# A change to a kernel

A Trainium2 kernel in raw Bass. Each change is traced through the code before it is run; then its result is given, and at the end why.

## The inputs

The reference program's inputs, by name, type and shape:

~~~text
x: float32 [8, 256, 1024]
ctx_4096: float32 [8, 256, 1024]
mask_1x1xSxS2_bk0: bool [1, 1, 256, 256]
g_xattn: float32 [1]
g_ffn: float32 [1]
L0_xattn_Wq: float32 [1024, 4096]
L0_xattn_Wk: float32 [1024, 1024]
L0_xattn_Wv: float32 [1024, 1024]
L0_xattn_Wo: float32 [4096, 1024]
L0_ffn_W_base: float32 [1024, 1024]
L0_ffn_b_base: float32 [1024]
L0_ffn_W_gate: float32 [8, 1024]
L0_ffn_W_thr: float32 [1, 1024]
L0_ffn_b_thr: float32 [1]
L0_ffn_A: float32 [8, 16, 1024]
L0_ffn_B: float32 [8, 1024, 16]
~~~

## The kernel

This version passes the check below. Parts that the changes do not touch are left out, as marked.

~~~python
import concourse.bass as bass
from concourse import mybir
from contextlib import ExitStack
F32 = mybir.dt.float32
F32R = mybir.dt.float32r
F16 = mybir.dt.float16
U8 = mybir.dt.uint8
ALU = mybir.AluOpType
ACT = mybir.ActivationFunctionType
AX = mybir.AxisListType.X
P = 128
NB, S, D = 8, 256, 1024
HQ, HK, DH = 32, 8, 128
GQ = HQ // HK
ROWS = NB * S
PAIR = 2 * S
NP = ROWS // PAIR
TP = PAIR // P
DC = D // P
E, R = 8, 16
# ... lines 21 to 26 stand in the diff
WS = 64.0
QS = 4.0
# ... lines 29 to 32 left out
BS = 8.0
PAIRS_PER_HALF = 2
NIT = 2 * HK
# ... lines 36 to 41 stand in the diff
        return
    eng.wait_ge(sem, value)
def build(nc, x, ctx, mask, g_xattn, g_ffn, wq, wk, wv, wo, w_base, b_base, w_gate, w_thr, b_thr, a_dn, b_up,
          tables, out):
    x_rows = x.rearrange("b s d -> (b s) d")
    ctx_rows = ctx.rearrange("b s d -> (b s) d")
    out_rows = out.rearrange("b s d -> (b s) d")
    mask_rows = mask.rearrange("a b t s -> (a b t) s").rearrange("(k p) s -> p k s", p=P)
    k_scr = nc.dram_tensor("k_scr", (HK, NP, P, 2 * PAIR), F16, kind="Internal").ap()
    v_scr = nc.dram_tensor("v_scr", (HK, NP, P, TP * 2 * DH), F16, kind="Internal").ap()
    xn_scr = nc.dram_tensor("xn_scr", (NP, P, 2 * DC * PAIR), F16, kind="Internal").ap()
    x1_scr = nc.dram_tensor("x1_scr", (ROWS, D), F32, kind="Internal").ap()
    with ExitStack() as whole:
        def sem(name):
            return whole.enter_context(nc.semaphore(name))
        def sb(stack, name, shape, dt):
            return stack.enter_context(nc.sbuf_tensor(name, shape, dt))
        bank = [whole.enter_context(nc.psum_tensor(f"bank{i}", [P, 512], F32)) for i in range(8)]
        tab = sb(whole, "tab", [P, 2 * S + P], F32)
        cos_k, sin_k, ident = tab[:, 0:S], tab[:, S:2 * S], tab[:, 2 * S:2 * S + P]
# ... lines 62 to 64 left out
        gates = sb(whole, "gates", [P, 8], F32)
# ... lines 66 to 72 left out
        ctx_raw = sb(ph1, "ctx_raw", [P, TP, D], F32)
        x_raw = sb(ph1, "x_raw", [P, TP, D], F32)
        wv_hi = sb(ph1, "wv_hi", [P, DC, D], F16)
        wv_lo = sb(ph1, "wv_lo", [P, DC, D], F16)
        ct_hi = sb(ph1, "ct_hi", [P, DC, PAIR], F16)
        ct_lo = sb(ph1, "ct_lo", [P, DC, PAIR], F16)
        xst = sb(ph1, "xst", [P, 2, DC, PAIR], F16)
        NST1 = 3
        wst1 = sb(ph1, "wst1", [P, NST1, D], F32)
        kst = sb(ph1, "kst", [P, 2, 2, PAIR], F16)
        vst = sb(ph1, "vst", [P, HK, TP, 2, DH], F16)
        ka = sb(ph1, "ka", [P, 2, PAIR], F32)
        kb = sb(ph1, "kb", [P, PAIR], F32)
        stats = sb(ph1, "stats", [P, TP, 12], F32)
        mv = sb(ph1, "mv", [P, TP, 16], F32)
        mask_u8 = sb(ph1, "mask_u8", [P, 2, S], U8)
# ... lines 89 to 114 left out
        ph3 = ExitStack()
        wb_raw = sb(ph3, "wb_raw", [P, DC, D], F32)
        sb(ph3, "gap_wo_even", [P, 2, GQ, D], F16)
        bias_row = sb(ph3, "bias_row", [P, D], F32)
        b_raw = sb(ph3, "b_raw", [P, DC, E, R], F32)
        gsm = sb(ph3, "gsm", [P, 2, 64], F32)
        hw = sb(ph3, "hw", [P, E * R], F32)
        hwt = sb(ph3, "hwt", [P, 2, P], F16)
        stats3 = sb(ph3, "stats3", [P, 2, 12], F32)
# ... lines 124 to 139 stand in the diff
        a_raw, gt_raw = wst2[:, 0, :], wst2[:, 1, :]
# ... lines 141 to 143 left out
        tab_in = sem("tab_in")
        mask_in = sem("mask_in")
        g_in = sem("g_in")
        setup_dve = sem("setup_dve")
        ones_set = sem("ones_set")
        mask_tr = sem("mask_tr")
        tanh_g = sem("tanh_g")
        ctx_in = [sem(f"ctx_in{t}") for t in range(TP)]
        x_in = [sem(f"x_in{t}") for t in range(TP)]
# ... lines 153 to 158 left out
        tr_done = sem("tr_done")
        tr_hi = sem("tr_hi")
        tr_lo = sem("tr_lo")
# ... lines 162 to 169 left out
        v_lo = sem("v_lo")
        ln1_stat = sem("ln1_stat")
        ln1_rstd = sem("ln1_rstd")
        ln1 = sem("ln1")
        mhalf_set = sem("mhalf_set")
        k_out = [sem("k_out0"), sem("k_out1")]
        v_out = sem("v_out")
# ... lines 177 to 183 left out
        y_out = [sem("y_out0"), sem("y_out1")]
        q_done = sem("q_done")
        q_a = sem("q_a")
        q_read = sem("q_read")
# ... lines 188 to 191 left out
        tanh_done = sem("tanh_done")
# ... lines 193 to 198 left out
        den_read = sem("den_read")
# ... lines 200 to 207 left out
        y_done = [sem("y_done0"), sem("y_done1")]
        y_added = [sem("y_added0"), sem("y_added1")]
        wb_in = [sem("wb_in0"), sem("wb_in1")]
        bup_in = sem("bup_in")
        g3_in = sem("g3_in")
        b3_in = sem("b3_in")
        x1_in = [sem(f"x1_in{t}") for t in range(NX)]
        tr3_done = sem("tr3_done")
        tr3_hi = sem("tr3_hi")
        tr3_lo = sem("tr3_lo")
# ... lines 218 to 220 left out
        ln3 = sem("ln3")
# ... lines 222 to 231 left out
        ffn_done = sem("ffn_done")
# ... lines 233 to 281 stand in the diff
                    if n - NST1 < 8:
                        sp.wait_ge(wk_lo_set, n - NST1 + 1)
                    else:
                        sp.wait_ge(wv_lo_set, n - NST1 - 8 + 1)
                if n < 8:
                    src, c = wk[:, n * DH:(n + 1) * DH], DC
                else:
# ... lines 289 to 295 stand in the diff
                sp.wait_ge(k_lo, q * HK + g + 1)
                sp.dma_start(k_scr[g, q, :, :], kst[:, g % 2, :, :].rearrange("p a t -> p (a t)")
                             ).then_inc(k_out[g % 2], 16)
            def store_xn(q, more):
                sp.wait_ge(tr_lo, after_bank(q, more, "x", 7))
# ... lines 301 to 314 left out
            def pair_io(q, more_ctx):
                for g in range(HK):
                    store_k(q, g)
                    if isinstance(q, int) and q == 0 and g < TP:
                        load_first(g)
                for t in range(TP):
                    if t == TP - 1:
                        for r in range(TP):
                            sp.wait_ge(tr_done, after_bank(q, True, "x", 7))
                            sp.dma_start(x_raw[:, r, :], x_rows[bass.ds(q * PAIR + PAIR + r * P, P), :]
                                         ).then_inc(x_in[r], 16)
                    if more_ctx:
                        sp.wait_ge(tr_done, after_bank(q, True, "ctx", 2 * t + 1))
                        sp.dma_start(ctx_raw[:, t, :], ctx_rows[bass.ds(q * PAIR + 2 * PAIR + t * P, P), :]
# ... lines 329 to 345 stand in the diff
                if j < 4:
                    src = wq[2 * j * P:(2 * j + 2) * P, bass.ds(g * GQ * DH, GQ * DH)].rearrange(
                        "(c p) n -> p c n", p=P)
                    dst = wst2[:, j % 2, :].rearrange("p (c n) -> p c n", c=2)
                else:
# ... lines 351 to 356 stand in the diff
                sp.dma_start(vt[:, b, :, :, :].rearrange("p t a d -> p (t a d)"), v_scr[g, q, :, :]
                             ).then_inc(kv_in[b], 16)
            def load_xn(b, half):
                sp.dma_start(xn[:, b, :, :, :].rearrange("p a c t -> p (a c t)"),
                             xn_scr[half * PAIRS_PER_HALF + b, :, :]).then_inc(xn_in[b], 16)
# ... lines 362 to 366 left out
            def store_y(b, half):
                sp.dma_start(y_rows(x1_scr, b, half), y[:, b, :, :]).then_inc(y_out[b], 16)
            sp.wait_ge(k_done, HK * NP)
# ... lines 370 to 377 stand in the diff
            sp.wait_ge(tr_done, NTR1)
            for k in range(2):
                sp.wait_ge(k_out[k], 16 * HK * NP // 2)
# ... lines 381 to 434 left out
            with sp.Fori(HK + 1, NIT - 1) as it:
                loads(it, 1, it - HK)
            loads(NIT - 1, 1, HK - 1, last=True)
# ... lines 438 to 445 stand in the diff
            sp.dma_start(a_raw, a_dn.rearrange("e r d -> (e r) d")).then_inc(g3_in, 16)
            sp.dma_start(gt_raw[0:E, :], w_gate).then_inc(g3_in, 16)
# ... lines 448 to 480 stand in the diff
        def _(pool):
            nc.gpsimd.memset(mhalf[:, :], -0.5).then_inc(mhalf_set, 1)
            pool.wait_ge(mhalf_set, 1)
            def inverse_std(stat, rstd, n, m):
                pool.wait_ge(stat, 8 * n + 8)
                nc.gpsimd.tensor_tensor(m[:, 3:4], m[:, 2:3], mhalf[:, :], ALU.pow).then_inc(rstd, 1)
            def wv_low(n):
                f, j = divmod(n - 8, 4)
                w = wst1[:, n % NST1, :]
                cols = (slice(None), slice(2 * j, 2 * j + 2), slice(f * 512, (f + 1) * 512))
                pool.wait_ge(wv_hi_set, n - 7)
                nc.gpsimd.tensor_scalar(w, w, WS, 1.0, ALU.mult, ALU.mult).then_inc(wv_scaled, 1)
# ... lines 493 to 503 stand in the diff
                                            ).then_inc(k_lo, 1)
                    if isinstance(q, int) and q == 0:
# ... lines 506 to 514 stand in the diff
                    pool.wait_ge(exp_done, 2 * s + b + 1)
# ... lines 516 to 539 left out
            for u in range(NX):
                biased(NT - NX + u, u)
                if u < NX - 2:
# ... lines 543 to 559 stand in the diff
                if n < 8:
                    dst, c, done = wk_hi[:, :, n * DH:(n + 1) * DH], DC, wk_hi_set
                else:
# ... lines 563 to 570 stand in the diff
                    at_least(act, q_done, 8 * it if not isinstance(it, int) or it > 0 else 0)
                    dst = wq_s[par][:, 0, 2 * j:2 * j + 2, :].rearrange("p c n -> p (c n)")
# ... lines 573 to 580 left out
            def pair(q, more):
                for g in range(HK):
                    act.wait_ge(k_roped, HK * q + g + 1)
                    at_least(act, k_out[g % 2], 16 * (4 * q + g // 2))
                    nc.scalar.activation(kst[:, g % 2, 0, :], ka[:, g % 2, :], ACT.Copy).then_inc(k_hi, 1)
                    if isinstance(q, int) and q == 0:
# ... lines 587 to 593 stand in the diff
                            continue
# ... lines 595 to 604 stand in the diff
                        split_piece(v, v, 0, 0)
                    t, f = divmod(v, 2)
# ... lines 607 to 658 left out
            o_high(NSTEP - 1, PAIRS_PER_HALF - 1, GQ - 1)
            def bank3_hi(n, dst, src, scale=1.0):
# ... lines 661 to 674 stand in the diff
                    xt_high(i + 1, 1 - par)
                act.wait_ge(gmax, i + 1)
                nc.scalar.activation(gsm[:, par, 0:E], bank[6][:, E * R:E * R + E], ACT.Exp,
                                     bias=gsm[:, par, 9:10], scale=1.0 / WS).then_inc(gexp, 1)
# ... lines 679 to 691 left out
        def _(dve):
            setup = [0]
            def link(ins):
                setup[0] += 1
                ins.then_inc(setup_dve, 1)
# ... lines 697 to 718 stand in the diff
                if j < 4:
                    hi, lo = (wq_s[par][:, k, 2 * j:2 * j + 2, :].rearrange("p c n -> p (c n)") for k in range(2))
# ... lines 721 to 741 left out
            def statistics(stat, n, src, st, m):
                for k in range(2):
                    i = nc.vector.bn_stats(st[:, 6 * k:6 * k + 6], src[:, 512 * k:512 * k + 512])
                i.then_inc(stat, 1)
                groups = st.rearrange("p (g k) -> p g k", k=3)
                dve.wait_ge(stat, 8 * n + 1)
                nc.vector.tensor_reduce(m[:, 1:2], groups[:, :, 1], AX, ALU.add).then_inc(stat, 1)
                dve.wait_ge(stat, 8 * n + 2)
                nc.vector.tensor_scalar(m[:, 0:1], m[:, 1:2], 0.25, None, ALU.mult).then_inc(stat, 1)
                dve.wait_ge(stat, 8 * n + 3)
                nc.vector.tensor_scalar(m[:, 4:8], groups[:, :, 1], m[:, 0:1], None, ALU.subtract).then_inc(stat, 1)
                dve.wait_ge(stat, 8 * n + 4)
                nc.vector.scalar_tensor_tensor(m[:, 8:12], m[:, 4:8], D / 4.0, m[:, 4:8], ALU.mult, ALU.mult
                                               ).then_inc(stat, 1)
                dve.wait_ge(stat, 8 * n + 5)
                nc.vector.tensor_tensor(m[:, 12:16], m[:, 8:12], groups[:, :, 2], ALU.add).then_inc(stat, 1)
                dve.wait_ge(stat, 8 * n + 6)
                nc.vector.tensor_reduce(m[:, 1:2], m[:, 12:16], AX, ALU.add).then_inc(stat, 1)
                dve.wait_ge(stat, 8 * n + 7)
                nc.vector.tensor_scalar(m[:, 2:3], m[:, 1:2], 1.0 / D, EPS, ALU.mult, ALU.add).then_inc(stat, 1)
# ... lines 762 to 774 stand in the diff
                half = [P // 2, 2, S]
                lo, hi = slice(0, P // 2), slice(P // 2, P)
                nc.vector.tensor_tensor(ra[:, :].rearrange(two, b=2), src[:, :].rearrange(two, b=2),
# ... lines 778 to 794 left out
                q_low(0)
# ... lines 796 to 802 stand in the diff
                    rope(bank[2 + g % 2], ka[:, g % 2, :], kb, cos_k, sin_k, kr_a, kr_read, k_roped, n)
                    if isinstance(q, int) and q == 0:
                        for m in first_pieces(g):
# ... lines 806 to 822 stand in the diff
                        split_piece(v, v, 0)
                    t, f = divmod(v, 2)
                    dve.wait_ge(v_hi, 2 * TP * q + v + 1)
# ... lines 826 to 831 stand in the diff
                pair(q, True)
            pair(NP - 1, False)
# ... lines 834 to 881 left out
            steps(0, 0, first=True)
            with dve.Fori(0, NIT // 2 - 1) as j:
                steps(2 * j + 1, 1)
# ... lines 885 to 892 stand in the diff
            def bank3_lo(n, dst, hi, src, scale=1.0):
                dve.wait_ge(tr3_hi, n + 1)
                nc.vector.scalar_tensor_tensor(dst, src, scale, hi, ALU.mult, ALU.subtract).then_inc(tr3_lo, 1)
            banks = list(weight_banks())
            def banks_beside(k):
# ... lines 898 to 922 stand in the diff
                    cols = slice(512 * f, 512 * f + 512)
                    nc.vector.scalar_tensor_tensor(out_t[:, par, cols], bank[2 * par + f][:, :], gates[:, 5:6],
                                                   x1t[:, slot, cols], ALU.mult, ALU.add).then_inc(out_set, 1)
            def tile(i, u, first=False, more=1):
# ... lines 927 to 951 left out
                nc.vector.tensor_tensor(hw[:, :].rearrange("p (e r) -> p e r", e=E),
                                        bank[6][:, 0:E * R].rearrange("p (e r) -> p e r", e=E),
# ... lines 954 to 960 stand in the diff
            def sum_chain(dve, G, i):
# ... lines 962 to 979 left out
        def _(pe):
            mm = nc.tensor.matmul
            def three(dst, st_hi, st_lo, mv_hi, mv_lo, start, stop):
                mm(dst, st_hi, mv_hi, start=start, stop=False)
                mm(dst, st_hi, mv_lo, start=False, stop=False)
                return mm(dst, st_lo, mv_hi, start=False, stop=stop)
            def transpose4(done, dst, srcs):
                for k, src in enumerate(srcs):
# ... lines 988 to 1002 stand in the diff
                                                mask_f[:, k, c * P:(c + 1) * P], ident)
# ... lines 1004 to 1007 left out
            def q_part(n, qbank, par, b, h, part):
                if part == 0:
                    at_least(pe, q_read, n - 1)
                cols = slice(h * DH, (h + 1) * DH)
                for c in range(4 * part, 4 * part + 4):
                    i = three(bank[qbank][:, :], wq_s[par][:, 0, c, cols], wq_s[par][:, 1, c, cols],
                              xn[:, b, 0, c, :], xn[:, b, 1, c, :], c == 0, c == DC - 1)
                if part == 1:
                    i.then_inc(q_done, 1)
# ... lines 1017 to 1022 left out
            def pair(q, more):
                for g in range(HK):
                    if isinstance(q, int) and q == 0:
                        pe.wait_ge(wk_lo_set, g + 1)
                    if g == 0:
                        pe.wait_ge(tr_lo, DC + 16 * q)
                    at_least(pe, kr_read, HK * q + max(g - 1, 0))
                    for c in range(DC):
                        w = slice(g * DH, (g + 1) * DH)
# ... lines 1032 to 1038 stand in the diff
                    for k, (slot, kind, m) in transposes(more):
# ... lines 1040 to 1052 stand in the diff
                    if v < 2:
                        pe.wait_ge(wv_lo_set, 4 + 4 * v)
# ... lines 1055 to 1065 left out
            def av(p, pb):
                at_least(pe, o_lo, p)
                for b in range(2):
                    pe.wait_ge(p_hi, 2 * p + b + 1)
                    pe.wait_ge(p_lo, 2 * p + b + 1)
                    for k in range(2):
                        t = 2 * b + k
# ... lines 1073 to 1089 stand in the diff
                    b_now, h = divmod(u, GQ)
                    lagged = not (first and u < GQ)
                    ends = last and u == SPI - 1
# ... lines 1093 to 1107 left out
                    if not ends:
                        if nu == 0:
                            pe.wait_ge(w_lo, 8 * it + 8 + 4)
# ... lines 1111 to 1119 stand in the diff
                        if h == 0:
# ... lines 1121 to 1175 stand in the diff
                pe.wait_ge(tr3_lo, NTR3W + 2 * i + 2)
                at_least(pe, hw_set, i)
# ... lines 1178 to 1217 left out
def kernel(**inputs):
# ... lines 1219 to 1223 left out
    def give(name, a):
        arrays[name] = a
        args.append(nc.dram_tensor(name, a.shape, mybir.dt.from_np(a.dtype), kind="ExternalInput").ap())
# ... lines 1227 to 1233 left out
~~~

## The check

Each version is built for the chip and then run in the instruction-level simulator with its race detector on. The run must end, and the outputs must be finite and agree with the reference within bounds. A version can fail by a data race, a semaphore race, a deadlock, NaN or inf, wrong values, a read of memory that it has not written, or a refusal by the build. The simulator fills memory that was never written with NaN and refuses most reads of bytes that still belong to an earlier tile.

## Change 1, to the kernel above

~~~diff
--- before.py
+++ after.py
@@ -21,6 +21,7 @@
 NG = E + 1
 HGW = E * R + NG
 NT = ROWS // P
+GROUPS = (2, 0, 1, 3)
 EPS = 1e-5
 ATTN_MULT = 0.08838834764831845
 MAX_ATTN = 30.0
@@ -36,6 +37,8 @@
 SPI = PAIRS_PER_HALF * GQ
 NSTEP = NIT * SPI
 FIRST_Q = 2 * TP - 1
+FIRST_W1 = 3
+FIRST_XT = 6
 LAG = GQ
 def at_least(eng, sem, value):
     if isinstance(value, int) and value <= 0:
@@ -124,16 +127,16 @@
         mv3 = sb(ph3, "mv3", [P, 2, 16], F32)
         thr_bias = sb(ph3, "thr_bias", [P, 8], F32)
         sb(ph3, "gap_small", [P, 1600], F32)
-        NX = 4
-        x1t = sb(ph3, "x1t", [P, NX, D], F32)
-        out_t = sb(ph3, "out_t", [P, 2, D], F32)
-        sb(ph3, "gap_y", [P, 2, D], F32)
+        NX = TP
+        x1t = y[:, 0, :, :]
+        sb(ph3, "gap_y", [P, PAIRS_PER_HALF, TP, D], F32)
         ag_hi = sb(ph3, "ag_hi", [P, DC, HGW + 1], F16)
         ag_lo = sb(ph3, "ag_lo", [P, DC, HGW + 1], F16)
         bt_hi = sb(ph3, "bt_hi", [P, D], F16)
         bt_lo = sb(ph3, "bt_lo", [P, D], F16)
         sb(ph3, "gap_e", [P, 1968], F32)
-        sb(ph3, "gap_wo_odd", [P, 2, GQ, D], F16)
+        out_t = sb(ph3, "out_t", [P, 2, D], F32)
+        sb(ph3, "gap_wo_odd", [P, 2, D], F32)
         xn2 = sb(ph3, "xn2", [P, 2, D], F32)
         xt_hi = sb(ph3, "xt_hi", [P, 2, DC, P], F16)
         xt_lo = sb(ph3, "xt_lo", [P, 2, DC, P], F16)
@@ -233,49 +236,43 @@
         out_set = sem("out_set")
         out_out = [sem("out_out0"), sem("out_out1")]
         NTR1 = 2 * DC * NP
+        TR_BANKS = (0, 1, 6, 7)
         def transposes(more):
             order = []
             for v in range(2 * TP):
                 if more and v >= 2:
                     order.append((v, "ctx", v - 2))
-                order.append((v if more else v // 2, "x", v))
+                beside = range(3 * (v - 5), min(3 * (v - 4), DC)) if more else range(2 * v, min(2 * v + 2, DC))
+                order += [(v, "x", m) for m in beside if m >= 0]
             if more:
                 order += [(2 * TP, "ctx", 6), (2 * TP, "ctx", 7)]
             return list(enumerate(order))
         def first_pieces(g):
             return [range(3, 5), range(5, 7), range(7, 9), range(9, 11), range(11, 13), range(13, 14), range(14, 15),
                     range(15, 16)][g]
-        def norm_slots(q):
-            first = isinstance(q, int) and q == 0
-            return [(3 + t if first else 2 * t, t) for t in range(TP)]
         def after_bank(q, more, kind, which):
             return DC + 16 * q + 1 + [k for k, (_, a, b) in transposes(more) if (a, b) == (kind, which)][0]
         NTR3W = 2 * DC + DC + 2
+        W_BANKS = (2, 3, 0, 1)
         def weight_banks():
             n = 0
             for f in range(2):
                 for c in range(DC):
                     yield (n, wb_hi[:, c, f * 512:(f + 1) * 512], wb_lo[:, c, f * 512:(f + 1) * 512],
-                           bank[n % 2][:, :], WS)
+                           bank[W_BANKS[n % 4]][:, :], WS)
                     n += 1
             for c in range(DC):
-                yield n, ag_hi[:, c, 0:HGW], ag_lo[:, c, 0:HGW], bank[n % 2][:, 0:HGW], WS
+                yield n, ag_hi[:, c, 0:HGW], ag_lo[:, c, 0:HGW], bank[W_BANKS[n % 4]][:, 0:HGW], WS
                 n += 1
             for f in range(2):
                 yield (n, bt_hi[:, f * 512:(f + 1) * 512], bt_lo[:, f * 512:(f + 1) * 512],
-                       bank[n % 2][:, :], BS)
+                       bank[W_BANKS[n % 4]][:, :], BS)
                 n += 1
         def beside(k):
-            return range(3 * k + 3, min(3 * k + 6, NTR3W))
+            return range(4 * k + 4, min(4 * k + 8, NTR3W))
         block = whole.enter_context(nc.Block())
         @block.sync
         def _(sp):
-            sp.dma_start(tab[:, :], tables).then_inc(tab_in, 16)
-            for t in range(TP):
-                sp.dma_start(ctx_raw[:, t, :], ctx_rows[t * P:(t + 1) * P, :]).then_inc(ctx_in[t], 16)
-            sp.dma_start(mask_u8[:, :, :], mask_rows).then_inc(mask_in, 16)
-            sp.dma_start(gates[:, 0:1], g_xattn.partition_broadcast(P)).then_inc(g_in, 16)
-            sp.dma_start(gates[:, 1:2], g_ffn.partition_broadcast(P)).then_inc(g_in, 16)
             def load_w(n):
                 f, j = divmod(n % 8, 4)
                 if n >= NST1:
@@ -289,7 +286,19 @@
                     src, c = wv[2 * j * P:(2 * j + 2) * P, f * 512:(f + 1) * 512], 2
                 sp.dma_start(wst1[:, n % NST1, :].rearrange("p (c n) -> p c n", c=c),
                              src.rearrange("(c p) n -> p c n", p=P)).then_inc(wst1_in[n % NST1], 16)
-            for n in range(8):
+            sp.dma_start(tab[:, :], tables).then_inc(tab_in, 16)
+            def load_ctx(tiles):
+                for t in tiles:
+                    sp.dma_start(ctx_raw[:, t, :], ctx_rows[t * P:(t + 1) * P, :]).then_inc(ctx_in[t], 16)
+            load_ctx(range(2))
+            load_w(0)
+            load_ctx(range(2, TP))
+            load_w(1)
+            load_w(2)
+            sp.dma_start(mask_u8[:, :, :], mask_rows).then_inc(mask_in, 16)
+            sp.dma_start(gates[:, 0:1], g_xattn.partition_broadcast(P)).then_inc(g_in, 16)
+            sp.dma_start(gates[:, 1:2], g_ffn.partition_broadcast(P)).then_inc(g_in, 16)
+            for n in range(3, 8):
                 load_w(n)
             def store_k(q, g):
                 sp.wait_ge(k_hi, q * HK + g + 1)
@@ -329,17 +338,6 @@
                                      ).then_inc(ctx_in[t], 16)
                 store_xn(q, True)
                 store_v(q)
-            pair_io(0, True)
-            with sp.Fori(1, NP - 2) as q:
-                pair_io(q, True)
-            pair_io(NP - 2, False)
-            for g in range(HK):
-                store_k(NP - 1, g)
-            sp.wait_ge(v_out, 16 * (NP - 1))
-            def store_v_tile(t):
-                sp.wait_ge(v_lo, (NP - 1) * 2 * TP + 2 * (t + 1))
-                sp.dma_start(v_scr[:, NP - 1, :, t * 2 * DH:(t + 1) * 2 * DH].rearrange("g p n -> p g n"),
-                             vst[:, :, t, :, :].rearrange("p g a d -> p g (a d)")).then_inc(v_out, 16)
             def load_piece(n_first, n, g):
                 j = n_first
                 at_least(sp, w_lo, n - 1)
@@ -351,6 +349,19 @@
                     src = wo[bass.ds(g * GQ * DH + (j - 4) * DH, P), :]
                     dst = wst2[:, j % 2, :]
                 sp.dma_start(dst, src).then_inc(wst2_in[j % 2], 16)
+            pair_io(0, True)
+            with sp.Fori(1, NP - 2) as q:
+                pair_io(q, True)
+            pair_io(NP - 2, False)
+            for g in range(HK):
+                if g >= HK - 2:
+                    load_piece(g - HK + 2, g - HK + 2, 0)
+                store_k(NP - 1, g)
+            sp.wait_ge(v_out, 16 * (NP - 1))
+            def store_v_tile(t):
+                sp.wait_ge(v_lo, (NP - 1) * 2 * TP + 2 * (t + 1))
+                sp.dma_start(v_scr[:, NP - 1, :, t * 2 * DH:(t + 1) * 2 * DH].rearrange("g p n -> p g n"),
+                             vst[:, :, t, :, :].rearrange("p g a d -> p g (a d)")).then_inc(v_out, 16)
             def load_kv(b, g, half):
                 q = half * PAIRS_PER_HALF + b
                 sp.dma_start(kt[:, b, :, :].rearrange("p a t -> p (a t)"), k_scr[g, q, :, :]).then_inc(kv_in[b], 16)
@@ -370,8 +381,7 @@
             sp.wait_ge(xn_out, 32)
             for b in range(PAIRS_PER_HALF):
                 load_xn(b, 0)
-                for j in range(2 * b, 2 * b + 2):
-                    load_piece(j, j, 0)
+                load_piece(2 + b, 2 + b, 0)
             store_v_tile(0)
             load_piece(4, 4, 0)
             store_xn(NP - 1, False)
@@ -438,8 +448,6 @@
             def load_base(f):
                 for o in range(4 * f, 4 * f + 4):
                     sp.dma_start(wb_raw[:, o, :], w_base[o * P:(o + 1) * P, :]).then_inc(wb_in[f], 16)
-            def load_x1(i, slot):
-                sp.dma_start(x1t[:, slot, :], x1_scr[bass.ds(i * P, P), :]).then_inc(x1_in[slot], 16)
             sp.wait_ge(w_lo, 8 * NIT)
             sp.wait_ge(q_done, NSTEP - GQ)
             load_base(0)
@@ -448,33 +456,26 @@
             sp.dma_start(gt_raw[E:NG, :], w_thr).then_inc(g3_in, 16)
             sp.wait_ge(q_done, NSTEP)
             load_base(1)
-            for k in range(2):
-                sp.wait_ge(y_added[k], NSTEP - LAG)
-            store_y(0, 1)
             sp.wait_ge(av_done, NSTEP)
             b_by_o = b_up.rearrange("e (k p) r -> k p e r", p=P)
             for o in range(DC):
                 sp.dma_start(b_raw[:, o, :, :], b_by_o[o, :, :, :]).then_inc(bup_in, 16)
             sp.dma_start(bias_row[:, :], b_base.partition_broadcast(P)).then_inc(b3_in, 16)
             sp.dma_start(thr_bias[:, 0:1], b_thr.partition_broadcast(P)).then_inc(b3_in, 16)
-            sp.wait_ge(y_out[0], 32)
-            for i in range(NX):
-                load_x1(i, i)
             for k in range(2):
                 sp.wait_ge(y_added[k], NSTEP)
             store_y(1, 1)
-            sp.wait_ge(y_out[1], 32)
-            def rows_io(i, u, more):
-                if more:
-                    sp.wait_ge(out_set, 2 * i + 2)
-                    load_x1(i + NX, u)
+            def rows_io(i, u, row, next_row):
                 sp.wait_ge(out_set, 2 * i + 2)
-                sp.dma_start(out_rows[bass.ds(i * P, P), :], out_t[:, u % 2, :]).then_inc(out_out[u % 2], 16)
-            with sp.Fori(0, NT // NX - 1) as j:
+                if next_row is not None:
+                    sp.dma_start(x1t[:, u, :], x1_scr[next_row * P:(next_row + 1) * P, :]).then_inc(x1_in[u], 16)
+                sp.dma_start(out_rows[row * P:(row + 1) * P, :], out_t[:, u % 2, :]).then_inc(out_out[u % 2], 16)
+            for k, group in enumerate(GROUPS):
+                if k == len(GROUPS) - 2:
+                    sp.wait_ge(y_out[1], 32)
                 for u in range(NX):
-                    rows_io(j * NX + u, u, True)
-            for u in range(NX):
-                rows_io(NT - NX + u, u, False)
+                    rows_io(k * NX + u, u, group * NX + u,
+                            GROUPS[k + 1] * NX + u if k + 1 < len(GROUPS) else None)
             for k in range(2):
                 sp.wait_ge(out_out[k], 16 * NT // 2)
         @block.gpsimd
@@ -493,11 +494,10 @@
                 pool.wait_ge(wv_scaled, n - 7)
                 nc.gpsimd.tensor_tensor(wv_lo[cols], w.rearrange("p (c n) -> p c n", c=2), wv_hi[cols], ALU.subtract
                                         ).then_inc(wv_lo_set, 1)
-            def pair(q):
+            def pair(q, more):
                 for g in range(HK):
-                    for slot, t in norm_slots(q):
-                        if slot == g:
-                            inverse_std(ln1_stat, ln1_rstd, TP * q + t, mv[:, t, :])
+                    if not more and g % 2 == 0:
+                        inverse_std(ln1_stat, ln1_rstd, TP * q + g // 2, mv[:, g // 2, :])
                     pool.wait_ge(k_hi, HK * q + g + 1)
                     at_least(pool, k_out[g % 2], 16 * (4 * q + g // 2))
                     nc.gpsimd.tensor_tensor(kst[:, g % 2, 1, :], ka[:, g % 2, :], kst[:, g % 2, 0, :], ALU.subtract
@@ -506,9 +506,13 @@
                         for n in first_pieces(g):
                             if n >= 8:
                                 wv_low(n)
-            pair(0)
-            with pool.Fori(1, NP) as q:
-                pair(q)
+                if more:
+                    for t in range(TP):
+                        inverse_std(ln1_stat, ln1_rstd, TP * q + t, mv[:, t, :])
+            pair(0, True)
+            with pool.Fori(1, NP - 1) as q:
+                pair(q, True)
+            pair(NP - 1, False)
             pool.wait_ge(setup_dve, 11)
             def step(s):
                 for b in range(2):
@@ -543,17 +547,12 @@
                     inverse_std(ln3_stat, ln3_rstd, NT - NX + u + 2, mv3[:, u % 2, :])
         @block.scalar
         def _(act):
-            act.wait_ge(g_in, 32)
-            nc.scalar.activation(gates[:, 2:4], gates[:, 0:2], ACT.Tanh).then_inc(tanh_g, 1)
-            def bank_hi(n, par, dst):
-                act.wait_ge(tr_done, n + 1)
-                src = bank[par][:, :]
+            def bank_hi(first, n, dst):
+                act.wait_ge(tr_done, first + n + 1)
+                src = bank[TR_BANKS[n % 4]][:, :]
                 if len(dst.shape) == 3:
                     src = src.rearrange("p (a b) -> p a b", a=dst.shape[1])
                 nc.scalar.activation(dst, src, ACT.Copy).then_inc(tr_hi, 1)
-            for m in range(DC):
-                t, f = divmod(m, 2)
-                bank_hi(m, m % 2, ct_hi[:, 4 * f:4 * f + 4, t * P:(t + 1) * P])
             def split_w1(n):
                 f, j = divmod(n % 8, 4)
                 act.wait_ge(wst1_in[n % NST1], 16 * (n // NST1 + 1))
@@ -563,8 +562,15 @@
                     dst, c, done = wv_hi[:, 2 * j:2 * j + 2, f * 512:(f + 1) * 512], 2, wv_hi_set
                 nc.scalar.activation(dst, wst1[:, n % NST1, :].rearrange("p (c n) -> p c n", c=c),
                                      ACT.Copy, scale=WS).then_inc(done, 1)
-            for n in range(NST1):
+            for m in range(DC):
+                t, f = divmod(m, 2)
+                bank_hi(0, m, ct_hi[:, 4 * f:4 * f + 4, t * P:(t + 1) * P])
+                if m == FIRST_W1:
+                    split_w1(0)
+            for n in range(1, NST1):
                 split_w1(n)
+            act.wait_ge(g_in, 32)
+            nc.scalar.activation(gates[:, 2:4], gates[:, 0:2], ACT.Tanh).then_inc(tanh_g, 1)
             def split_piece(n, j, par, it):
                 act.wait_ge(wst2_in[j % 2], 16 * (n // 2 + 1))
                 if j < 4:
@@ -587,7 +593,7 @@
                         for n in first_pieces(g):
                             split_w1(n)
                 for v in range(2 * TP + 1):
-                    if not more and v == FIRST_Q + 1:
+                    if not more and v == FIRST_Q:
                         q_high(0)
                     for k, (slot, kind, m) in transposes(more):
                         if slot != v:
@@ -595,10 +601,10 @@
                         t, f = divmod(m, 2)
                         if kind == "ctx":
                             act.wait_ge(v_done, 2 * TP * q + 2 * (t + 1))
-                            bank_hi(DC + 16 * q + k, k % 2, ct_hi[:, 4 * f:4 * f + 4, t * P:(t + 1) * P])
+                            bank_hi(DC + 16 * q, k, ct_hi[:, 4 * f:4 * f + 4, t * P:(t + 1) * P])
                         else:
                             at_least(act, xn_out, 16 * q)
-                            bank_hi(DC + 16 * q + k, k % 2, xst[:, 0, m, :])
+                            bank_hi(DC + 16 * q, k, xst[:, 0, m, :])
                     if v == 2 * TP:
                         continue
                     if not more:
@@ -661,14 +667,14 @@
                 act.wait_ge(tr3_done, n + 1)
                 nc.scalar.activation(dst, src, ACT.Copy, scale=scale).then_inc(tr3_hi, 1)
             act.wait_ge(q_done, NSTEP)
-            for n, dst, _, src, scale in weight_banks():
-                bank3_hi(n, dst, src, scale)
             def xt_high(i, par):
                 for f in range(2):
                     at_least(act, hg_done, i - 1)
                     at_least(act, ffn_done, 2 * i - 2)
                     bank3_hi(NTR3W + 2 * i + f, xt_hi[:, par, 4 * f:4 * f + 4, :],
                              bank[4 + f][:, :].rearrange("p (c t) -> p c t", c=4))
+            for n, dst, _, src, scale in weight_banks():
+                bank3_hi(n, dst, src, scale)
             xt_high(0, 0)
             def tile(i, par, more):
                 if more:
@@ -697,22 +703,24 @@
                 dve.wait_ge(setup_dve, setup[0])
             link(nc.vector.memset(ones_w[:, :], 1.0))
             nc.vector.tensor_scalar(ones_r[:, :], ones_w[:, :], 1.0 / PS, None, ALU.mult).then_inc(ones_set, 1)
-            def bank_lo(n, par, dst, hi):
-                dve.wait_ge(tr_hi, n + 1)
-                src = bank[par][:, :]
+            def bank_lo(first, n, dst, hi):
+                dve.wait_ge(tr_hi, first + n + 1)
+                src = bank[TR_BANKS[n % 4]][:, :]
                 if len(dst.shape) == 3:
                     src = src.rearrange("p (a b) -> p a b", a=dst.shape[1])
                 nc.vector.tensor_tensor(dst, src, hi, ALU.subtract).then_inc(tr_lo, 1)
-            for m in range(DC):
-                t, f = divmod(m, 2)
-                cols = (slice(None), slice(4 * f, 4 * f + 4), slice(t * P, (t + 1) * P))
-                bank_lo(m, m % 2, ct_lo[cols], ct_hi[cols])
             def wk_low(n):
                 dve.wait_ge(wk_hi_set, n + 1)
                 cols = (slice(None), slice(None), slice(n * DH, (n + 1) * DH))
                 nc.vector.scalar_tensor_tensor(wk_lo[cols], wst1[:, n % NST1, :].rearrange("p (c n) -> p c n", c=DC),
                                                WS, wk_hi[cols], ALU.mult, ALU.subtract).then_inc(wk_lo_set, 1)
-            for n in range(NST1):
+            for m in range(DC):
+                t, f = divmod(m, 2)
+                cols = (slice(None), slice(4 * f, 4 * f + 4), slice(t * P, (t + 1) * P))
+                bank_lo(0, m, ct_lo[cols], ct_hi[cols])
+                if m == FIRST_W1:
+                    wk_low(0)
+            for n in range(1, NST1):
                 wk_low(n)
             def split_piece(n, j, par):
                 dve.wait_ge(w_hi, n + 1)
@@ -762,13 +770,11 @@
             def normalise(rstd, done, n, src, dst, m):
                 dve.wait_ge(rstd, n + 1)
                 nc.vector.tensor_scalar(dst, src, m[:, 0:1], m[:, 3:4], ALU.subtract, ALU.mult).then_inc(done, 1)
-            def norm_x(q, g):
-                for slot, t in norm_slots(q):
-                    if slot == g:
-                        dve.wait_ge(x_in[t], 16 * (q + 1))
-                        statistics(ln1_stat, TP * q + t, x_raw[:, t, :], stats[:, t, :], mv[:, t, :])
-                    if slot == g - 1:
-                        normalise(ln1_rstd, ln1, TP * q + t, x_raw[:, t, :], x_raw[:, t, :], mv[:, t, :])
+            def x_statistics(q, t):
+                dve.wait_ge(x_in[t], 16 * (q + 1))
+                statistics(ln1_stat, TP * q + t, x_raw[:, t, :], stats[:, t, :], mv[:, t, :])
+            def x_normalise(q, t):
+                normalise(ln1_rstd, ln1, TP * q + t, x_raw[:, t, :], x_raw[:, t, :], mv[:, t, :])
             def rope(src, ra, rb, cos, sin, a_set, b_set, summed, n):
                 two = "p (b t) -> p b t"
                 wide = [P, 2, S]
@@ -796,7 +802,11 @@
             def pair(q, more):
                 for g in range(HK):
                     n = HK * q + g
-                    norm_x(q, g)
+                    if not more:
+                        if g % 2 == 0:
+                            x_statistics(q, g // 2)
+                        else:
+                            x_normalise(q, g // 2)
                     dve.wait_ge(k_done, n + 1)
                     at_least(dve, k_lo, HK * q + g - 1)
                     at_least(dve, k_roped, n)
@@ -806,17 +816,19 @@
                             if m < 8:
                                 wk_low(m)
                 for v in range(2 * TP + 1):
-                    if not more and v == FIRST_Q + 1:
+                    if not more and v == FIRST_Q:
                         first_q()
+                    if more and v < TP:
+                        x_statistics(q, v)
                     for k, (slot, kind, m) in transposes(more):
                         if slot != v:
                             continue
                         t, f = divmod(m, 2)
                         cols = (slice(None), slice(4 * f, 4 * f + 4), slice(t * P, (t + 1) * P))
                         if kind == "ctx":
-                            bank_lo(DC + 16 * q + k, k % 2, ct_lo[cols], ct_hi[cols])
+                            bank_lo(DC + 16 * q, k, ct_lo[cols], ct_hi[cols])
                         else:
-                            bank_lo(DC + 16 * q + k, k % 2, xst[:, 1, m, :], xst[:, 0, m, :])
+                            bank_lo(DC + 16 * q, k, xst[:, 1, m, :], xst[:, 0, m, :])
                     if v == 2 * TP:
                         continue
                     if not more:
@@ -826,6 +838,8 @@
                     nc.vector.scalar_tensor_tensor(
                         vst[:, 4 * f:4 * f + 4, t, 1, :], bank[4 + v % 2][:, :].rearrange("p (g d) -> p g d", g=4),
                         VS / WS, vst[:, 4 * f:4 * f + 4, t, 0, :], ALU.mult, ALU.subtract).then_inc(v_lo, 1)
+                    if more and v < TP:
+                        x_normalise(q, v)
             pair(0, True)
             masks_and_gates()
             with dve.Fori(1, NP - 1) as q:
@@ -885,8 +899,9 @@
                 steps(2 * j + 2, 0)
             steps(NIT - 1, 1, last=True)
             o_low(NSTEP - 1, PAIRS_PER_HALF - 1, GQ - 1)
-            def norm_tile(i, slot, par):
-                dve.wait_ge(x1_in[slot], 16 * (i // NX + 1))
+            def norm_tile(i, slot, par, x1_loads=0):
+                if not (isinstance(i, int) and i < NX):
+                    dve.wait_ge(x1_in[slot], 16 * x1_loads)
                 at_least(dve, tr3_done, NTR3W + 2 * (i - 1) if not (isinstance(i, int) and i < 2) else 0)
                 statistics(ln3_stat, i, x1t[:, slot, :], stats3[:, par, :], mv3[:, par, :])
                 normalise(ln3_rstd, ln3, i, x1t[:, slot, :], xn2[:, par, :], mv3[:, par, :])
@@ -898,25 +913,27 @@
                 for i in beside(k):
                     n, hi, lo, src, scale = banks[i]
                     bank3_lo(n, lo, hi, src, scale)
+            def xt_low(i, par):
+                for f in range(2):
+                    bank3_lo(NTR3W + 2 * i + f, xt_lo[:, par, 4 * f:4 * f + 4, :], xt_hi[:, par, 4 * f:4 * f + 4, :],
+                             bank[4 + f][:, :].rearrange("p (c t) -> p c t", c=4))
             banks_beside(-1)
+            for k in range(2):
+                dve.wait_ge(y_added[k], NSTEP - LAG)
             for t in range(TP):
                 for k in range(2):
                     add_y(NSTEP + t, PAIRS_PER_HALF - 1, t, k, 1)
                     banks_beside(2 * t + k)
-                if t >= 2:
-                    norm_tile(t - 2, t - 2, t - 2)
+                    if 2 * t + k == FIRST_XT:
+                        xt_low(0, 0)
+                if t < 2:
+                    norm_tile(t, t, t)
             dve.wait_ge(b3_in, 32)
             nc.vector.tensor_scalar(bias_row[:, :], bias_row[:, :], gates[:, 3:4], None, ALU.mult
                                     ).then_inc(bias_set, 1)
             nc.vector.tensor_scalar(thr_bias[:, 1:2], thr_bias[:, 0:1], 0.5, None, ALU.mult).then_inc(bias_set, 1)
-            def xt_low(i, par):
-                for f in range(2):
-                    bank3_lo(NTR3W + 2 * i + f, xt_lo[:, par, 4 * f:4 * f + 4, :], xt_hi[:, par, 4 * f:4 * f + 4, :],
-                             bank[4 + f][:, :].rearrange("p (c t) -> p c t", c=4))
-            xt_low(0, 0)
             def output(i, slot, par):
                 at_least(dve, out_out[par], 16 * (i // 2))
-                dve.wait_ge(y_out[1], 32)
                 dve.wait_ge(x1_biased, i + 1)
                 for f in range(2):
                     dve.wait_ge(ffn_done, 2 * i + f + 1)
@@ -954,7 +971,7 @@
                                         G[:, 40:48].unsqueeze(2).broadcast_to([P, E, R]), ALU.mult
                                         ).then_inc(hw_set, 1)
                 if more >= 2:
-                    norm_tile(i + 2, (u + 2) % NX, par)
+                    norm_tile(i + 2, (u + 2) % NX, par, (i + 2) // NX)
                 dve.wait_ge(hwt_hi, i + 1)
                 nc.vector.tensor_tensor(hwt[:, 1, :], bank[7][:, 0:P], hwt[:, 0, :], ALU.subtract
                                         ).then_inc(hwt_lo, 1)
@@ -988,15 +1005,16 @@
                     i = nc.tensor.transpose(dst[:, k * P:(k + 1) * P], src, ident)
                 i.then_inc(done, 1)
             pe.wait_ge(tab_in, 16)
-            def ctx_bank(n, par, t, f):
-                at_least(pe, tr_lo, n - 1)
-                transpose4(tr_done, bank[par], [ctx_raw[:, t, (4 * f + k) * P:(4 * f + k + 1) * P] for k in range(4)])
+            def ctx_bank(first, n, t, f):
+                at_least(pe, tr_lo, first + n - 3)
+                transpose4(tr_done, bank[TR_BANKS[n % 4]], [ctx_raw[:, t, (4 * f + k) * P:(4 * f + k + 1) * P] for k in range(4)])
             for m in range(DC):
                 t, f = divmod(m, 2)
                 pe.wait_ge(ctx_in[t], 16)
-                ctx_bank(m, m % 2, t, f)
+                ctx_bank(0, m, t, f)
             def mask_banks():
                 pe.wait_ge(setup_dve, 10)
+                pe.wait_ge(tr_lo, DC + 16)
                 for c in range(2):
                     for k in range(2):
                         i = nc.tensor.transpose(bank[6][:, c * S + k * P:c * S + (k + 1) * P],
@@ -1032,7 +1050,8 @@
                         i = three(bank[2 + g % 2][:, :], wk_hi[:, c, w], wk_lo[:, c, w], ct_hi[:, c, :],
                                   ct_lo[:, c, :], c == 0, c == DC - 1)
                     i.then_inc(k_done, 1)
-                pe.wait_ge(ln1, TP * (q + 1))
+                if not (isinstance(q, int) and q == 0):
+                    pe.wait_ge(setup_dve, 13)
                 for v in range(2 * TP + 1):
                     if not more and v == FIRST_Q:
                         first_q()
@@ -1040,13 +1059,13 @@
                         if slot != v:
                             continue
                         t, f = divmod(m, 2)
-                        n = DC + 16 * q + k
                         if kind == "ctx":
                             pe.wait_ge(ctx_in[t], 16 * (q + 2))
-                            ctx_bank(n, k % 2, t, f)
+                            ctx_bank(DC + 16 * q, k, t, f)
                         else:
-                            pe.wait_ge(tr_lo, n - 1)
-                            transpose4(tr_done, bank[k % 2], [x_raw[:, t, m * P:(m + 1) * P] for t in range(TP)])
+                            pe.wait_ge(tr_lo, DC + 16 * q + k - 3)
+                            pe.wait_ge(ln1, TP * (q + 1))
+                            transpose4(tr_done, bank[TR_BANKS[k % 4]], [x_raw[:, t, m * P:(m + 1) * P] for t in range(TP)])
                     if v == 2 * TP:
                         continue
                     t, f = divmod(v, 2)
@@ -1073,17 +1092,40 @@
                         i = three(bank[5][:, b * S:(b + 1) * S], vt[:, pb, t, 0, :], vt[:, pb, t, 1, :],
                                   w_s[:, 0, b, k, :], w_s[:, 1, b, k, :], k == 0, k == 1)
                 i.then_inc(av_done, 1)
-            def wo_part(s, ob, par, t, k):
-                at_least(pe, y_added[k], s - LAG)
+            def wo_part(s, ob, par, t, k, heads=range(GQ)):
+                if heads[0] == 0:
+                    at_least(pe, y_added[k], s - LAG)
                 rows, cols = slice(t * P, (t + 1) * P), slice(512 * k, 512 * k + 512)
-                for h in range(GQ):
+                for h in heads:
                     i = three(bank[6 + k][:, :], o_s[:, ob, h, 0, rows], o_s[:, ob, h, 1, rows],
                               wo_s[par][:, 0, h, cols], wo_s[par][:, 1, h, cols], h == 0, h == GQ - 1)
-                i.then_inc(y_done[k], 1)
+                if heads[-1] == GQ - 1:
+                    i.then_inc(y_done[k], 1)
             pe.wait_ge(tr_lo, NTR1)
-            pe.wait_ge(v_lo, 2 * TP * NP)
-            pe.wait_ge(setup_dve, 13)
-            pe.wait_ge(ones_set, 1)
+            def banks_beside(j):
+                for n in beside(j):
+                    if n == 0:
+                        pe.wait_ge(q_read, NSTEP)
+                    if n == 2:
+                        pe.wait_ge(tanh_done, 2 * NSTEP)
+                    at_least(pe, tr3_lo, n - 3)
+                    b = bank[W_BANKS[n % 4]]
+                    if n < 2 * DC:
+                        f, c = divmod(n, DC)
+                        if c == 0:
+                            pe.wait_ge(wb_in[f], 16 * 4)
+                        transpose4(tr3_done, b, [wb_raw[:, 4 * f + k, c * P:(c + 1) * P] for k in range(4)])
+                    elif n < 3 * DC:
+                        c = n - 2 * DC
+                        pe.wait_ge(g3_in, 16 * 3)
+                        nc.tensor.transpose(b[:, 0:P], a_raw[:, c * P:(c + 1) * P], ident)
+                        nc.tensor.transpose(b[:, P:HGW], gt_raw[0:NG, c * P:(c + 1) * P], ident[0:NG, 0:NG]
+                                            ).then_inc(tr3_done, 1)
+                    else:
+                        f = n - 3 * DC
+                        pe.wait_ge(bup_in, 16 * DC)
+                        transpose4(tr3_done, b,
+                                   [b_raw[:, 4 * f + k, :, :].rearrange("p e r -> p (e r)") for k in range(4)])
             def steps(it, par, first=False, last=False):
                 for u in range(SPI):
                     s = SPI * it + u
@@ -1111,9 +1153,11 @@
                         if nh == 0:
                             pe.wait_ge(xn_in[nb], 16 * (1 + ((it + 1) // HK if nu == 0 else it // HK)))
                         q_part(s + 1, 2 + nu % 2, npar, nb, nh, 0)
+                    if not lagged:
+                        q_part(s + 1, 2 + nu % 2, npar, nb, nh, 1)
                     if not (first and u == 0):
                         av(s - 1, ((u - 1) % SPI) // GQ)
-                    if not ends:
+                    if lagged and not ends:
                         q_part(s + 1, 2 + nu % 2, npar, nb, nh, 1)
                     wpar = par if b_now == 1 else 1 - par
                     if lagged:
@@ -1121,55 +1165,39 @@
                             pe.wait_ge(w_lo, 8 * (it + 1) if b_now == 1 else 8 * it)
                             pe.wait_ge(o_lo, s)
                         wo_part(s, 1 - b_now, wpar, h, 0)
+                        wo_part(s, 1 - b_now, wpar, h, 1, range(1))
+                    if first and u == 0:
+                        pe.wait_ge(v_lo, 2 * TP * NP)
+                        pe.wait_ge(ones_set, 1)
+                    if ends:
+                        banks_beside(-1)
                     at_least(pe, den_read, s)
                     pe.wait_ge(esum_lo, s + 1)
                     for k in range(2):
                         i = mm(bank[4][:, :], ones_r[:, :], esum_r[:, k, :], start=k == 0, stop=k == 1)
                     i.then_inc(den_done, 1)
                     if lagged:
-                        wo_part(s, 1 - b_now, wpar, h, 1)
+                        wo_part(s, 1 - b_now, wpar, h, 1, range(1, GQ))
             steps(0, 0, first=True)
             with pe.Fori(0, NIT // 2 - 1) as j:
                 steps(2 * j + 1, 1)
                 steps(2 * j + 2, 0)
             steps(NIT - 1, 1, last=True)
             av(NSTEP - 1, PAIRS_PER_HALF - 1)
-            def free3(n):
-                at_least(pe, tr3_lo, n - 1)
-            def banks_beside(j):
-                for n in beside(j):
-                    free3(n)
-                    b = bank[n % 2]
-                    if n < 2 * DC:
-                        f, c = divmod(n, DC)
-                        if c == 0:
-                            pe.wait_ge(wb_in[f], 16 * 4)
-                        transpose4(tr3_done, b, [wb_raw[:, 4 * f + k, c * P:(c + 1) * P] for k in range(4)])
-                    elif n < 3 * DC:
-                        c = n - 2 * DC
-                        pe.wait_ge(g3_in, 16 * 3)
-                        nc.tensor.transpose(b[:, 0:P], a_raw[:, c * P:(c + 1) * P], ident)
-                        nc.tensor.transpose(b[:, P:HGW], gt_raw[0:NG, c * P:(c + 1) * P], ident[0:NG, 0:NG]
-                                            ).then_inc(tr3_done, 1)
-                    else:
-                        f = n - 3 * DC
-                        pe.wait_ge(bup_in, 16 * DC)
-                        transpose4(tr3_done, b,
-                                   [b_raw[:, 4 * f + k, :, :].rearrange("p e r -> p (e r)") for k in range(4)])
-            pe.wait_ge(tanh_done, 2 * NSTEP)
-            banks_beside(-1)
+            def xt_banks(i, par):
+                pe.wait_ge(ln3, i + 1)
+                at_least(pe, tr3_lo, NTR3W + 2 * i if not (isinstance(i, int) and i == 0) else 0)
+                for f in range(2):
+                    transpose4(tr3_done, bank[4 + f], [xn2[:, par, (4 * f + k) * P:(4 * f + k + 1) * P]
+                                                       for k in range(4)])
             pe.wait_ge(o_lo, NSTEP)
             for t in range(TP):
                 for k in range(2):
                     wo_part(NSTEP + t, PAIRS_PER_HALF - 1, 1, t, k)
                     banks_beside(2 * t + k)
-            def xt_banks(i, par):
-                pe.wait_ge(ln3, i + 1)
-                for f in range(2):
-                    free3(NTR3W + 2 * i + f)
-                    transpose4(tr3_done, bank[4 + f], [xn2[:, par, (4 * f + k) * P:(4 * f + k + 1) * P]
-                                                       for k in range(4)])
-            xt_banks(0, 0)
+                    if 2 * t + k == FIRST_XT:
+                        pe.wait_ge(den_read, NSTEP)
+                        xt_banks(0, 0)
             pe.wait_ge(y_added[0], NSTEP)
             pe.wait_ge(y_added[1], NSTEP)
             def tile(i, par, more):
~~~

### Trace

1. Hunks in order.
- Constants: GROUPS, FIRST_W1, FIRST_XT.
- SBUF phase 3: x1t becomes `y[:, 0, :, :]`, gap_y grows, out_t moves into gap_wo_odd.
- Order helpers: TR_BANKS, transposes, W_BANKS, beside.
- SP: prologue loads reordered; load_piece 0 and 1 earlier; pair 2's store and the x1 preload dropped; rows_io unrolled by group.
- Pool: inverse_std placement.
- ACT: bank_hi banks, split_w1(0) after m=3, tanh later, q_high(0) at v=7.
- DVE: the same banks, x statistics in the V slots, first_q at v=7, xt_low earlier, y_out wait dropped.
- PE: four transpose banks, setup_dve wait moved, wo_part split by heads, banks_beside(-1) inside the last step, xt_banks(0) before the last wo_part.

2. Constants: NB*S=2048 rows, PAIR=512, NP=4, TP=4, DC=8, NIT=16, SPI=8, NSTEP=128, NT=16. With more, ctx 0..5 stand at slots 2..7; x is 0-2, 3-5, 6-7 at slots 5, 6, 7; ctx 6 and 7 at slot 8: 16 in total. Without more, two x at each of slots 0..3: 8. Sum 8+48+8=64=NTR1. Slots never decrease, so PE, ACT and DVE walk one order.

3. Is a transpose bank reused too soon? Entry n uses `TR_BANKS[n % 4]` and waits `tr_lo, first + n - 3`, which is entry n-4 read by DVE, itself after ACT through tr_hi. The bases 0, 8, 24, 40, 56 are multiples of 4, so rotation continues across pairs: n=8+16 reuses bank 0 last used by entry 20, and waits for 21. K uses banks 2, 3 and V uses 4, 5. Disjoint.

4. Bank 6 also holds the mask transposes. Those wait `tr_lo, DC + 16` = 24, all of pair 0. DVE runs masks_and_gates after pair(0), so the 24 is already its past. Later pairs wait `setup_dve, 13` before their first transpose, the value the passing version required before bank 6 was written in phase 2. The mask reads themselves are left out. No cycle: DVE has left pair 0 by then.

5. ct overwrite: ACT waits `v_done, 2*TP*q + 2*(t+1)`. For ctx 0 at slot 2 that is V pieces 0 and 1, issued in slots 0 and 1; for ctx 7 at slot 8 it is all eight. Satisfiable, and DVE's ct_lo follows through tr_hi.

6. LayerNorm with more: DVE runs x_statistics(q,v) and x_normalise(q,v) for v=0..3; PE first needs ln1 at slot 5. Pool reaches the four inverse_std calls after its eight K parts, including wv_low(15) at g=7 of pair 0. DVE at v=0 waits for Pool, which needs only k_hi and k_out. PE's ctx transposes at slots 2-4 do not need ln1. For the last pair, even g has statistics and odd g normalise; Pool serves g//2 at even g before waiting k_hi. Rstd order 4q+t agrees on both sides. In-place x_raw writes follow the reload, which waits for tr_done of x 7.

7. Prologue: w0..w2 need no wait. ACT does split_w1(0) after m=3 and DVE wk_low(0) after m=3, both inside the eight entries; PE m=4 needs tr_lo 1 beside its load, ctx_in[2]. SP's load_w(3) waits wk_lo_set 1, which DVE gives. Tanh waits g_in 32, and those DMAs are issued before load_w(3).

8. load_piece(0) and (1) now go out at g=6, 7 of the last pair, ahead of `k_done, HK * NP`. Does wst2 sit on live phase 1 bytes? The wst2 allocation is left out, so this stays open. Counts: piece 2 waits w_lo 1, piece 3 w_lo 2, so wst2_in[j%2] never has two loads in flight. ACT's pieces come in V slots that need nothing later from SP.

9. first_q: PE was already at v==FIRST_Q=7; ACT and DVE now match before V piece 7. The removed `v_lo` and `ones_set` waits return at step 0 before den (bank 4); bank 5 is first written by av at step 1. Banks 0, 1, 6, 7 are covered by `tr_lo, NTR1`.

10. wo_part split: heads range(1) starts bank 7 at h=0; den goes to bank 4; heads 1..3 continue and increment y_done. The PSUM page of the Trainium skill confines a start's clearing to its own bank, so bank 7's open group survives both den and banks_beside(-1). The y_added wait is kept at head 0.

11. banks_beside(-1) at step 127: n=0..3 on banks 2, 3, 0, 1. `q_read, NSTEP` frees 2 and 3, `tanh_done, 2 * NSTEP` frees 0 and 1; n-3≤0 needs no tr3_lo. Can it lock den(127)? Tanh of step 127 precedes esum_lo 128, which den needs anyway. wb_in[0] needs w_lo 128, already required of PE at u=4, and q_done 124. ACT consumes these banks only after o_high(127), DVE after o_low(127); neither must finish before den. SP lines 438-445 partly stay unseen.

12. Tail: beside gives 4-7, 8-11, up to 24-25 at k=5, none at 6; all 26 precede xt_banks(0). ACT and DVE use the same order. n=4 waits tr3_lo 1; DVE does 0..3 before its first add_y. xt_banks(0) writes banks 4 and 5: `den_read, NSTEP` and the earlier `o_lo, NSTEP` free them, and ln3 1 comes from norm_tile(0) after t=0. Later tiles wait tr3_lo 26+2i. No cycle.

13. Does xt_high(0) hit bytes that the last wo_part(t=3,k=1) reads, o_s or odd wo_s? wo_s odd is out_t plus gap, 8192+8192=16384 bytes as before. Which bytes underlie xt_hi is not printed. xn2 on its own was already written while t=3 was unread in the old order, so earlier norm_tile adds no new buffer. xt_hi stays the weakest spot.

14. Addresses: the old x1t+out_t+gap_y is 16+8+8 KiB=32 KiB; the new gap_y is 2*4*1024*4=32 KiB. The rest stays put. out_t first takes a write after ffn_done, later than every wo_part; the TensorE page says MATMULs complete in program order, so odd wo_s is dead.

15. x1t: y[:,0] of half 1 is pair 2, rows 8..11 tiles, first in GROUPS. DVE waits both y_added 124 before norm_tile, so its own adds have landed. norm_tile(0..3) needs no x1_in; i=4 waits 16*(4//4)=16, the first load; i=15 waits 48, the third and last. No symbolic i is below 4. A load of slot u waits out_set 2i+2, after the last read. Pool's biased lines are left out.

16. x1_scr: pairs 0 and 1 are half 0's; the overwrite of y in half 1 must already follow their stores, though its wait is left out. Pair 3 is loaded at k=2, after `y_out[1], 32`. Output rows use the same group, out_out reaches 128 each. Pair 2 is never read from DRAM.

17. Weighing: no printed line gives a race, a cycle or a wrong row. The riskiest access is x1t read straight from y, closed by `dve.wait_ge(y_added[k], NSTEP - LAG)`. The overlays of wst2 and xt_hi remain unseen; if one were live the first failure would be a data race. The forecast is a pass.

Verdict before the run: it passes the check (chance of passing: 75 in 100).

### Result

The version passed the check.

## Why change 1 passed

A near version read memory that it had not written, or went out of bounds:

~~~text
RuntimeError: Attempt to read data for sbuf tensor x1t (id: 65) accessed memory that's potentially conflicting with
  - y (line 61, 
~~~

From that version to this one:

~~~diff
--- before.py
+++ after.py
@@ -129,6 +129,6 @@
         sb(ph3, "gap_small", [P, 1600], F32)
         NX = TP
-        x1t = sb(ph3, "x1t", [P, NX, D], F32)
-        sb(ph3, "gap_y", [P, TP, D], F32)
+        x1t = y[:, 0, :, :]
+        sb(ph3, "gap_y", [P, PAIRS_PER_HALF, TP, D], F32)
         ag_hi = sb(ph3, "ag_hi", [P, DC, HGW + 1], F16)
         ag_lo = sb(ph3, "ag_lo", [P, DC, HGW + 1], F16)
~~~

The likeliest break was `x1t`. The change drops the store of the last half's first pair and normalises it where it lies in `y`: for i < `NX`, `norm_tile` skips `x1_in` and reads `x1t[:, slot, :]` with no load behind it.

The line that keeps this legal is `x1t = y[:, 0, :, :]`: the read goes through the tensor that `add_y` wrote. Order comes from `dve.wait_ge(y_added[k], NSTEP - LAG)`, 124 for both k.

The near version has `x1t = sb(ph3, "x1t", [P, NX, D], F32)`, a second tensor. Its message says that a read of `x1t` "accessed memory that's potentially conflicting with" `y`: the bytes still belonged to `y`, and nothing had been written under the name `x1t`. The rule, from the stated check and the message, is that the simulator refuses most reads of bytes that do not go through the tensor that last wrote them.

The space does not differ: `x1t` 16 KiB plus `gap_y` 16 KiB there, `gap_y` 2·4·1024·4 = 32 KiB here, so later addresses stay put. Whether the near version would compute right values on a chip was not run.

The trace in hindsight. The forecast was right. Step 15 decided it, with the sum in step 14; it gave the order but not the ownership rule on which the near version fails.

Step 8 is false in "V slots that need nothing later from SP": ACT's `split_piece(2, ...)` waits `wst2_in[0]` at 32, and piece 2 is loaded only after SP's `sp.wait_ge(k_done, HK * NP)` and `sp.wait_ge(xn_out, 32)`. It still closes: PE ends its K parts before the V slots, the `xn_out` count comes from earlier pairs, and the piece's own wait, `w_lo` 1, is met by DVE's split in slot 0.

Step 6 is false in "which needs only k_hi and k_out": in pair 0 Pool's `wv_low` also waits for `wv_hi_set`, which ACT gives among its K parts, before its V slots.

Step 11 is false in "SP lines 438-445 partly stay unseen": they stand whole in the diff. Step 13 holds for the first slot of `xn2` only: the old order wrote `xn2[:, 1]` after t=3 had been added, and the new order writes it after t=1.

Steps 4, 8, 13, 15 and 16 left points to unseen lines. The pass settles, for the simulator, the open overlays of `wst2` (step 8) and `xt_hi` (step 13).

To carry over. When a change stops reloading a buffer and reads an earlier phase's result in place, check that the read goes through the tensor that wrote those bytes, not a new one laid over them, and that a wait covers the last write.
